# A change to a kernel

A Trainium2 kernel in Tile for eight cores. Each change is traced through the code before it is run; then its result is given, and at the end why.

## The inputs

From the reference program:

~~~python
kernel_name = 'mk_conv_seq_d2_conv_nchw512_r2_33354e'
~~~

The reference program's inputs, by name, type and shape, before any split over the cores:

~~~text
x: bfloat16 [8, 256, 32, 32]
L0_conv_Wq: bfloat16 [32, 256]
L0_conv_bq: bfloat16 [32]
L0_conv_Wk: bfloat16 [32, 256]
L0_conv_bk: bfloat16 [32]
L0_conv_Wv: bfloat16 [256, 256]
L0_conv_bv: bfloat16 [256]
L0_conv_gamma: bfloat16 [1]
L1_conv_norm_w: bfloat16 [256]
L1_conv_norm_b: bfloat16 [256]
L1_conv_q_w: bfloat16 [256, 256]
L1_conv_q_b: bfloat16 [256]
L1_conv_k_w: bfloat16 [256, 256]
L1_conv_k_b: bfloat16 [256]
L1_conv_v_w: bfloat16 [256, 256]
L1_conv_v_b: bfloat16 [256]
L1_conv_proj_w: bfloat16 [256, 256]
L1_conv_proj_b: bfloat16 [256]
~~~

## The kernel

This version passes the check below.

~~~python
from contextlib import ExitStack
import ml_dtypes
import numpy as np
from concourse import mybir
from concourse.kernels.custom_comms.operand import get_peer_info
from concourse.libnrt import ArmIdentity
BF = mybir.dt.bfloat16
F32 = mybir.dt.float32
AF = mybir.ActivationFunctionType
ALU = mybir.AluOpType
AX = mybir.AxisListType
EPS = 1e-5
def input_shard_spec():
    return {"x": (("core_a", "core_b", "hbm"), None, None, None)}
def _consts():
    c = np.zeros((128, 256), np.float32)
    c[:, 0:128] = np.eye(128)
    c[:, 128:256] = np.kron(np.eye(16), np.ones((8, 8))) / 8192.0
    return c.astype(ml_dtypes.bfloat16)
def _chip(arm):
    base = int(arm) // 8 * 8
    return [ArmIdentity(base + k, n=256) for k in range(8)]
def kernel(tc, ins, outs):
    nc = tc.nc
    out = outs[0]
    ins = {n: t[tuple(slice(None) for _ in t.shape)] for n, t in ins.items()}
    POOL, SP = mybir.EngineType.Pool, mybir.EngineType.SP
    ENG = {mybir.EngineType.PE, mybir.EngineType.Activation, mybir.EngineType.DVE, mybir.EngineType.Pool, mybir.EngineType.SP}
    V, S, T, G = nc.vector, nc.scalar, nc.tensor, nc.gpsimd
    cdram = nc.inline_tensor(_consts(), name="consts")
    col = lambda ap: ap.rearrange("(k p) -> p k", p=128)
    with (
        tc.sbuf_pool(name="const", bufs=1) as cp,
        tc.sbuf_pool(name="work", bufs=2) as wp,
        tc.psum_pool(name="ps", bufs=2) as pp,
        tc.manual_schedule(engines=ENG),
        ExitStack() as stack,
    ):
        big = lambda name: pp.tile([128, 2, 512], F32, name=name, tag="big", bufs=3)
        one = lambda name: pp.tile([128, 512], F32, name=name, tag="one", bufs=2)
        wqk = cp.tile([32, 512], BF, name="wqk")
        rep = cp.tile([32, 2, 64], BF, name="rep")
        bq = cp.tile([32, 1], BF, name="bq")
        cst = cp.tile([128, 256], BF, name="cst")
        xb = cp.tile([128, 2, 1024], BF, name="xb")
        wvT = cp.tile([128, 2, 256], BF, name="wvT")
        qw = cp.tile([128, 2, 256], BF, name="qw")
        kw = cp.tile([128, 2, 256], BF, name="kw")
        vw = cp.tile([128, 2, 256], BF, name="vw")
        pwT = cp.tile([128, 2, 256], BF, name="pwT")
        gam = cp.tile([128, 1], BF, name="gam")
        cols = cp.tile([128, 6, 2], BF, name="cols")
        xv = ins["x"].rearrange("b (k p) h w -> p (b k) (h w)", p=128)
        wrow = lambda n: ins[n].rearrange("(k p) c -> p k c", p=128)
        nc.sync.dma_start(out=wqk[:, 256:512], in_=ins["L0_conv_Wk"])
        nc.gpsimd.dma_start(out=wqk[:, 0:256], in_=ins["L0_conv_Wq"])
        for lo, hi in ((0, 256), (256, 512), (512, 1024)):
            nc.sync.dma_start(out=xb[:, :, lo:hi], in_=xv[:, :, lo:hi])
        nc.gpsimd.dma_start(out=bq[:], in_=ins["L0_conv_bq"].unsqueeze(1))
        G.memset(rep[:], 1.0)
        G.affine_select(out=rep[:], in_=rep[:], pattern=[[0, 2], [-1, 64]], compare_op=ALU.is_equal, fill=0.0, base=0, channel_multiplier=1)
        rep = rep[:].rearrange("p a b -> p (a b)")
        nc.sync.dma_start_transpose(out=wvT[:], in_=ins["L0_conv_Wv"])
        CH = [(k, lo, 256) for k in range(2) for lo in range(0, 1024, 256)]
        NCH = len(CH)
        fin = [cp.tile([128, w], BF, name=f"fin{c}") for c, (_, _, w) in enumerate(CH)]
        recv = [cp.tile([128, 8, w], BF, name=f"recv{c}") for c, (_, _, w) in enumerate(CH)]
        ov = out.rearrange("b (k p) h w -> p b k (h w)", p=128)
        PT = [cp.tile([128, 8, 128], BF, name=f"pt{t}") for t in range(8)]
        nc.gpsimd.dma_start(out=gam[:], in_=ins["L0_conv_gamma"].unsqueeze(0).to_broadcast([128, 1]))
        for j, n in enumerate(("L0_conv_bv", "L1_conv_norm_w", "L1_conv_norm_b", "L1_conv_q_b", "L1_conv_v_b", "L1_conv_proj_b")):
            nc.gpsimd.dma_start(out=cols[:, j, :], in_=col(ins[n]))
        for t, n in ((qw, "L1_conv_q_w"), (kw, "L1_conv_k_w"), (vw, "L1_conv_v_w")):
            nc.sync.dma_start(out=t[:], in_=wrow(n))
        nc.sync.dma_start(out=cst[:], in_=cdram[:])
        nc.sync.dma_start_transpose(out=pwT[:], in_=ins["L1_conv_proj_w"])
        BV, NW, NB, QB, VB, PB = range(6)
        ident = cst[:, 0:128]
        warm = cp.tile([128, 512], BF, name="warm")
        half = cp.tile([128, 2], F32, name="half")
        vT = cp.tile([128, 8, 256], BF, name="vT")
        V.memset(warm[:], 0.0)
        V.memset(half[:], -0.5)
        ones = cp.tile([128, 128], BF, name="ones")
        V.memset(ones[:], 1.0)
        def heat(n, w=512, dst=None):
            pw_ = one("heat") if dst is None else dst
            for _ in range(n):
                T.matmul(pw_[:, 0:w], warm[:, 0:128], warm[:, 0:w], start=True, stop=True)
        heat(5)
        w2 = cp.tile([128, 4, 128], BF, name="w2")
        bb0 = cp.tile([128, 1], F32, name="bb0")
        pqa, pk0, pk1 = big("pqa"), big("pk0"), big("pk1")
        psh = pk1[:, 1, :]
        psk, psq = one("psk"), one("psq")
        for k in range(2):
            T.matmul(psk[:, k * 128:(k + 1) * 128], wqk[:, 256 + k * 128:256 + (k + 1) * 128], rep, start=True, stop=True)
        heat(2, 352, dst=psh)
        V.tensor_copy(w2[:, 2:4, :], psk[:, 0:256].rearrange("p (a b) -> p a b", a=2))
        for k in range(2):
            T.matmul(psq[:, k * 128:(k + 1) * 128], wqk[:, k * 128:(k + 1) * 128], rep, start=True, stop=True)
        S.copy(w2[:, 0:2, :], psq[:, 0:256].rearrange("p (a b) -> p a b", a=2))
        q4 = cp.tile([128, 1024], BF, name="q4")
        k4 = cp.tile([128, 1024], BF, name="k4")
        def project(dst, wi, lo, hi):
            for k in range(2):
                T.matmul(dst, w2[:, wi + k, :], xb[:, k, lo:hi], start=k == 0, stop=k == 1)
        project(pk0[:, 0, 0:256], 2, 0, 256)
        T.matmul(psh[:, 0:1], rep, bq[:], start=True, stop=True)
        V.tensor_copy(bb0[:], psh[:, 0:1])
        project(pk0[:, 0, 256:512], 2, 256, 512)
        project(pk1[:, 0, :], 2, 512, 1024)
        project(pqa[:, 0, 0:128], 0, 0, 128)
        pqb = one("pqb")
        project(pqb[:, 0:384], 0, 128, 512)
        V.tensor_copy(k4[:, 0:512], pk0[:, 0, :])
        S.copy(k4[:, 512:1024], pk1[:, 0, :])
        V.tensor_scalar(q4[:, 0:128], pqa[:, 0, 0:128], bb0[:], None, ALU.add)
        V.tensor_scalar(q4[:, 128:512], pqb[:, 0:384], bb0[:], None, ALU.add)
        x1 = cp.tile([128, 2, 1024], BF, name="x1")
        negm = cp.tile([128, 8], F32, name="negm")
        s0 = cp.tile([128, 8], F32, name="s0")
        r0 = cp.tile([128, 8], F32, name="r0")
        sums = cp.tile([128, 5, 2, 2], F32, name="sums")
        gamf = cp.tile([128, 1], F32, name="gamf")
        gbv = cp.tile([128, 2], F32, name="gbv")
        gm = cp.tile([128, 128], F32, name="gm")
        dg = cp.tile([128, 8, 128], BF, name="dg")
        xg = cp.tile([128, 2, 256], F32, name="xg")
        rbs = cp.tile([128, 1024], F32, name="rbs")
        E, P, A = {}, {}, {}
        tl = lambda t: slice(t * 128, (t + 1) * 128)
        def scores0(t):
            E[t] = big(f"e{t}")
            for h in range(2):
                r = 64 * h
                T.matmul(E[t][:, h, :], q4[r:r + 64, tl(t)], k4[r:r + 64, h * 512:(h + 1) * 512], start=True, stop=True)
        def rowmax0(t):
            V.tensor_reduce(negm[:, t:t + 1], E[t][:], AX.XY, ALU.max, negate=True)
        def exp0(t):
            P[t] = wp.tile([128, 1024], BF, name=f"p{t}", tag="p", bufs=8)
            S.activation(P[t][:], E[t][:].rearrange("p a b -> p (a b)"), AF.Exp, bias=negm[:, t:t + 1], accum_out=s0[:, t:t + 1])
        def recip0(lo, hi):
            V.reciprocal(r0[:, lo:hi], s0[:, lo:hi])
            for t in range(lo, hi):
                if t == 7:
                    V.tensor_scalar(dg[:, t, :], ident, r0[:, t:t + 1], gamf[:], ALU.mult, ALU.mult)
                    continue
                G.tensor_scalar(dg[:, t, :], ident, r0[:, t:t + 1], gamf[:], ALU.mult, ALU.mult)
        def trans0(t):
            nc.sync.dma_start_transpose(out=PT[t][:], in_=P[t][:])
        def spread0(t):
            if t == 0:
                A["rb"] = big("rb")
            T.matmul(A["rb"][:, t // 4, (t % 4) * 128:(t % 4 + 1) * 128], ones[:], dg[:, t, :], start=True, stop=True)
        def av0(t, ks=(0, 1)):
            c, a = (t // 2, t % 2) if t < 6 else (t - 3, 0)
            if a == 0 and c > 0:
                A[c] = big(f"a{c}")[:, 0, :] if c == 2 else one(f"a{c}")[:]
            for k in ks:
                o = k * 256 + a * 128
                for j in range(8):
                    T.matmul(A[c][:, o:o + 128], vT[:, j, k * 128:(k + 1) * 128], PT[t][:, j, :], start=j == 0, stop=j == 7)
        COL = (0, 256, 512, 768, 896)
        def scaled0(c, w):
            tmp = wp.tile([128, 2, 256], F32, name="tmp", tag="tmp", bufs=4)
            V.tensor_tensor(tmp[:, :, 0:w], A[c].rearrange("p (k i) -> p k i", k=2)[:, :, 0:w],
                            rbs[:, COL[c]:COL[c] + w].unsqueeze(1).to_broadcast([128, 2, w]), ALU.mult)
            return tmp
        def resid0(c, w):
            cs = slice(COL[c], COL[c] + w)
            tmp = scaled0(c, w)
            for k in range(2):
                V.scalar_tensor_tensor(x1[:, k, cs], tmp[:, k, 0:w], gbv[:, k:k + 1], xb[:, k, cs],
                                       ALU.add, ALU.add, accum_out=sums[:, c, k, 0:1])
        def square0(c, w):
            cs = slice(COL[c], COL[c] + w)
            sq = wp.tile([128, 256], BF, name="sq", tag="sq")
            for k in range(2):
                S.activation(sq[:, 0:w], x1[:, k, cs], AF.Square, accum_out=sums[:, c, k, 1:2])
        def resid0_pool(step):
            if step == 0:
                A["tmp"] = scaled0(0, 256)
                G.tensor_tensor(x1[:, :, 0:256], A["tmp"][:], xg[:], ALU.add)
            else:
                junk = wp.tile([128, 256], BF, name="junk", tag="junk")
                for k in range(2):
                    S.activation(junk[:], x1[:, k, 0:256], AF.Identity, accum_out=sums[:, 0, k, 0:1])
        def square0_last():
            sq = wp.tile([128, 256], BF, name="sq", tag="sq")
            S.activation(sq[:, 0:128], x1[:, 0, 896:1024], AF.Square, accum_out=sums[:, 4, 0, 1:2])
            sq2 = wp.tile([128, 256], BF, name="sq2", tag="sq2")
            V.scalar_tensor_tensor(sq2[:, 0:128], x1[:, 1, 896:1024], 1.0, x1[:, 1, 896:1024], ALU.mult, ALU.mult, accum_out=sums[:, 4, 1, 1:2])
        PV = {}
        def vals0(jp):
            PV[jp] = one("pv")
            for a in range(2):
                j = jp * 2 + a
                for k in range(2):
                    T.matmul(PV[jp][:, a * 256:(a + 1) * 256], xb[:, k, tl(j)], wvT[:, k, :], start=k == 0, stop=k == 1)
        def vals0_out(jp):
            dst, src = vT[:, jp * 2:jp * 2 + 2, :], PV[jp][:].rearrange("p (a b) -> p a b", a=2)
            if jp == 2:
                V.tensor_copy(dst, src)
            else:
                S.copy(dst, src)
        m1 = cp.tile([128, 2, 256], BF, name="m1")
        wpv = cp.tile([128, 2, 256], BF, name="wpv")
        u0 = cp.tile([128, 2], F32, name="u0")
        pbf = cp.tile([128, 2], F32, name="pbf")
        sp2 = lambda ap: ap.rearrange("p (a b) -> p a b", a=2)
        PW = []
        def prep_mm():
            pa, pb = big("pm1"), big("pm2")
            for k in range(2):
                for o in range(2):
                    T.matmul(pa[:, 0, k * 256:(k + 1) * 256], qw[:, o, k * 128:(k + 1) * 128], kw[:, o, :], start=o == 0, stop=o == 1)
            for k in range(2):
                for m in range(2):
                    T.matmul(pb[:, 0, k * 256:(k + 1) * 256], vw[:, m, k * 128:(k + 1) * 128], pwT[:, m, :], start=m == 0, stop=m == 1)
            for k in range(2):
                for o in range(2):
                    T.matmul(pb[:, 1, k:k + 1], kw[:, o, k * 128:(k + 1) * 128], cols[:, QB, o:o + 1], start=o == 0, stop=o == 1)
            PW.extend((pa, pb))
        G.tensor_copy(gamf[:], gam[:])
        vals0(0)
        scores0(0)
        rowmax0(0)
        vals0(1)
        scores0(1)
        pqc = one("pqc")
        project(pqc[:], 0, 512, 1024)
        scores0(2)
        rowmax0(1)
        vals0_out(0)
        vals0_out(1)
        exp0(0)
        trans0(0)
        S.activation(q4[:, 512:1024], pqc[:], AF.Identity, bias=bb0[:])
        G.tensor_copy(gm[:], cst[:, 128:256])
        rowmax0(2)
        vals0(2)
        vals0_out(2)
        scores0(3)
        vals0(3)
        exp0(1)
        trans0(1)
        vals0_out(3)
        for n in range(2, 8):
            exp0(n)
            trans0(n)
            if n == 3:
                av0(0, (0,))
            if n + 2 < 8:
                scores0(n + 2)
            if n < 7:
                rowmax0(n + 1)
            if n == 2:
                A[0] = one("a0")[:]
                heat(2, dst=A[0])
                G.tensor_scalar(gbv[:], cols[:, BV, :], gamf[:], None, ALU.mult)
                G.tensor_copy(pbf[:], cols[:, PB, :])
                for k in range(2):
                    G.tensor_scalar(xg[:, k, :], xb[:, k, 0:256], 1.0, gbv[:, k:k + 1], ALU.mult, ALU.add)
            if n == 3:
                av0(0, (1,))
            if n > 3:
                av0(n - 3)
            if n == 4:
                recip0(0, 4)
            if n == 5:
                for t in range(4):
                    spread0(t)
        recip0(4, 7)
        V.tensor_copy(rbs[:, 0:512], A["rb"][:, 0, :])
        resid0_pool(0)
        recip0(7, 8)
        for t in range(4, 8):
            spread0(t)
        S.copy(rbs[:, 512:1024], A["rb"][:, 1, :])
        av0(5)
        resid0(1, 256)
        resid0_pool(1)
        square0(0, 256)
        square0(1, 256)
        av0(6)
        resid0(2, 256)
        square0(2, 256)
        av0(7)
        resid0(3, 128)
        square0(3, 128)
        resid0(4, 128)
        square0_last()
        pg = one("pg")
        tot = cp.tile([128, 2, 2], F32, name="tot")
        nwn = cp.tile([128, 2], F32, name="nwn")
        G.tensor_scalar(nwn[:], cols[:, NW, :], -1.0, None, ALU.mult)
        G.tensor_tensor(tot[:], sums[:, 0], sums[:, 1], ALU.add)
        G.tensor_scalar(tot[:, :, 1:2], tot[:, :, 1:2], 1024.0 * EPS, None, ALU.add)
        G.tensor_tensor(tot[:], tot[:], sums[:, 2], ALU.add)
        pgm = lambda src, a, z: T.matmul(pg[:, 0:4], gm[:], src, start=a, stop=z)
        prep_mm()
        V.tensor_scalar(m1[:], sp2(PW[0][:, 0, :]), 1.0 / 16.0, None, ALU.mult)
        pbr = one("pbr")[:, 0:256]
        pgm(tot[:], True, False)
        pgm(sums[:, 3], False, False)
        pgm(sums[:, 4], False, True)
        pgv = pg[:, 0:4].rearrange("p (k s) -> p k s", k=2)
        msq = cp.tile([128, 2], F32, name="msq")
        nvar = cp.tile([128, 2], F32, name="nvar")
        rstd = cp.tile([128, 2], F32, name="rstd")
        ga = cp.tile([128, 2], F32, name="ga")
        gb = cp.tile([128, 2], BF, name="gb")
        gbh = cp.tile([128, 2], F32, name="gbh")
        uu = cp.tile([128, 2], F32, name="uu")
        uug = cp.tile([128, 2], F32, name="uug")
        ma = cp.tile([128, 2, 256], BF, name="ma")
        va = cp.tile([128, 2, 256], BF, name="va")
        brow = cp.tile([128, 256], BF, name="brow")
        g2 = cp.tile([128, 2, 1024], BF, name="g2")
        hb = big("pub")
        pub = hb[:, 1, 0:2]
        for m in range(2):
            T.matmul(pbr, cols[:, VB, m:m + 1].to_broadcast([128, 128]), pwT[:, m, :], start=m == 0, stop=False)
        heat(6, dst=hb[:, 0, :])
        mean = cp.tile([128, 2], F32, name="mean")
        S.activation(msq[:], pgv[:, :, 0], AF.Square)
        S.copy(mean[:], pgv[:, :, 0])
        S.copy(wpv[:], sp2(PW[1][:, 0, :]))
        S.mul(u0[:], PW[1][:, 1, 0:2], 1.0 / 16.0)
        for k in range(2):
            V.tensor_scalar(nvar[:, k:k + 1], pgv[:, k, 1:2], msq[:, k:k + 1], EPS, ALU.subtract, ALU.max)
        G.tensor_tensor(gbh[:], mean[:], nwn[:], ALU.mult)
        G.tensor_tensor(rstd[:], nvar[:], half[:], ALU.pow)
        V.tensor_mul(ga[:], rstd[:], cols[:, NW, :])
        G.tensor_tensor(gbh[:], gbh[:], rstd[:], ALU.mult)
        G.tensor_tensor(gb[:], gbh[:], cols[:, NB, :], ALU.add)
        for kk in range(2):
            for k in range(2):
                V.tensor_scalar(ma[:, k, kk * 128:(kk + 1) * 128], m1[:, k, kk * 128:(kk + 1) * 128], ga[:, k:k + 1], None, ALU.mult)
        cc = stack.enter_context(tc.collective(replica_groups=[list(range(8))], shared_outs=[r[:] for r in recv], sems=NCH))
        vr = cp.tile([128, 8, 256], BF, name="vr")
        vs = cp.tile([128, 8, 256], BF, name="vs")
        pall = cp.tile([128, 8, 1024], BF, name="pall")
        s1 = cp.tile([128, 8], F32, name="s1")
        r1 = cp.tile([128, 8], F32, name="r1")
        nm = cp.tile([128, 8], F32, name="nm")
        F = {}
        def gmm(h, kk, alloc):
            f = alloc(f"g2p{h}{kk}")
            F[h, kk] = f = f[:, 0, :] if alloc is big else f[:]
            for k in range(2):
                T.matmul(f, ma[:, k, kk * 128:(kk + 1) * 128], x1[:, k, h * 512:(h + 1) * 512], start=k == 0, stop=k == 1)
        def gev(h, kk, lo, hi):
            hs = slice(h * 512 + lo, h * 512 + hi)
            if kk == 0:
                V.tensor_scalar(g2[:, 0, hs], F[h, 0][:, lo:hi], uu[:, 0:1], ga[:, 0:1], ALU.add, ALU.mult)
            else:
                S.activation(g2[:, 1, hs], F[h, 1][:, lo:hi], AF.Identity, scale=ga[:, 1:2], bias=uug[:, 1:2])
        vraw = cp.tile([128, 4, 256], BF, name="vraw")
        def values1(j, off=0, fresh=True):
            if fresh:
                PV[j] = one(f"pv1{j}")
            else:
                PV[j] = PV[j - 1]
            for k in range(2):
                T.matmul(PV[j][:, off:off + 256], x1[:, k, tl(j)], va[:, k, :], start=k == 0, stop=k == 1)
        def values1_out(j):
            S.copy(vraw[:, j, :], PV[j][:, 0:256])
            G.tensor_tensor(vr[:, j, :], vraw[:, j, :], brow[:], ALU.add)
        E1 = {}
        def scores1(t):
            E1[t] = big(f"f{t}")
            for h in range(2):
                for k in range(2):
                    T.matmul(E1[t][:, h, :], g2[:, k, tl(t)], x1[:, k, h * 512:(h + 1) * 512], start=k == 0, stop=k == 1)
        def rowmax1(t):
            V.tensor_reduce(nm[:, t:t + 1], E1[t][:], AX.XY, ALU.max, negate=True)
        def exp1(t):
            S.activation(pall[:, t, :], E1[t][:].rearrange("p a b -> p (a b)"), AF.Exp, bias=nm[:, t:t + 1], accum_out=s1[:, t:t + 1])
        PO = {}
        def av_start(c):
            k, lo, w = CH[c]
            PO[c] = big(f"po{c}")[:, 0, 0:w]
            T.matmul(PO[c], ident, x1[:, k, lo:lo + w], start=True, stop=False)
        def av_mm(c, t):
            k, lo, w = CH[c]
            T.matmul(PO[c], vs[:, t, k * 128:(k + 1) * 128], pall[:, t, lo:lo + w], start=False, stop=t == 7)
        def finish(c):
            k = CH[c][0]
            if c % 2 == 0:
                S.activation(fin[c][:], PO[c], AF.Identity, bias=pbf[:, k:k + 1])
            else:
                V.tensor_scalar(fin[c][:], PO[c], pbf[:, k:k + 1], None, ALU.add)
        for k in range(2):
            for o in range(2):
                T.matmul(pub[:, k:k + 1], m1[:, o, k * 128:(k + 1) * 128], gb[:, o:o + 1], start=o == 0, stop=o == 1)
        gmm(0, 0, big)
        V.tensor_add(uu[:], pub, u0[:])
        V.tensor_mul(uug[:], uu[:], ga[:])
        gmm(0, 1, one)
        for kk in range(2):
            gev(0, kk, 0, 128)
        gmm(1, 0, big)
        for kk in range(2):
            gev(0, kk, 128, 512)
        gev(1, 0, 0, 512)
        for k in range(2):
            V.tensor_scalar(va[:, k, :], wpv[:, k, :], ga[:, k:k + 1], None, ALU.mult)
        scores1(0)
        for k in range(2):
            T.matmul(pbr, gb[:, k:k + 1].to_broadcast([128, 128]), wpv[:, k, :], start=False, stop=k == 1)
        gmm(1, 1, one)
        gev(1, 1, 0, 512)
        rowmax1(0)
        scores1(1)
        values1(0)
        scores1(2)
        rowmax1(1)
        exp1(0)
        S.copy(brow[:], pbr)
        values1_out(0)
        scores1(3)
        values1(1)
        for t in range(1, 8):
            if t + 1 < 8:
                rowmax1(t + 1)
            exp1(t)
            if t in (2, 3, 4):
                values1_out(t - 1)
            if t == 5:
                V.reciprocal(r1[:, 0:4], s1[:, 0:4])
                for u in range(4):
                    G.tensor_scalar(vs[:, u, :], vr[:, u, :], r1[:, u:u + 1], 1.0, ALU.mult, ALU.mult)
            if t + 3 < 8:
                scores1(t + 3)
                if t < 3:
                    values1(t + 1)
        bro2 = brow[:].unsqueeze(1).to_broadcast([128, 2, 256])
        for j in range(4, 8):
            values1(j, j % 2 * 256, j % 2 == 0)
        for c in range(2):
            av_start(c)
            for t in range(4):
                av_mm(c, t)
        V.tensor_tensor(vr[:, 4:6, :], sp2(PV[4][:]), bro2, ALU.add)
        V.reciprocal(r1[:, 4:7], s1[:, 4:7])
        for t in (4, 5):
            G.tensor_scalar(vs[:, t, :], vr[:, t, :], r1[:, t:t + 1], 1.0, ALU.mult, ALU.mult)
        V.tensor_tensor(vr[:, 6:8, :], sp2(PV[6][:]), bro2, ALU.add)
        V.reciprocal(r1[:, 7:8], s1[:, 7:8])
        for t in (6, 7):
            V.tensor_scalar(vs[:, t, :], vr[:, t, :], r1[:, t:t + 1], None, ALU.mult)
        for c in range(2):
            for t in (4, 6, 5, 7):
                av_mm(c, t)
        def own(c):
            k, lo, w = CH[c]
            nc.scalar.dma_start(out=ov[:, 0, k, lo:lo + w], in_=fin[c][:])
        for c in range(2):
            finish(c)
            own(c)
        for c in range(2, NCH):
            av_start(c)
            for t in range(8):
                av_mm(c, t)
            finish(c)
            own(c)
        for arm in tc.SwitchCoreId([POOL, SP], n=256):
            me = arm.logical % 8
            chip = _chip(arm)
            if me == 0:
                cc.wait_entry_barrier(synchronizes=[recv[0][:]])
                inc = sum(bin(get_peer_info(a.pa, arm.pa).peer_dma_mask).count("1") for a in chip if a.logical != arm.logical)
                def remote(c):
                    k, lo, w = CH[c]
                    cc.wait_inc(cc.sems[c], inc, acquire=[recv[c][:]])
                    nc.sync.dma_start(out=ov[:, 1:8, k, lo:lo + w], in_=recv[c][:, 1:8, :])
                for c in range(NCH):
                    remote(c)
            else:
                dst = next(a for a in chip if a.logical == arm.logical - me).pa
                info = get_peer_info(arm.pa, dst)
                for c in range(NCH):
                    cc.remote_dma(recv[c][:, me, :], fin[c][:], remote_sem=cc.sems[c], pid=info.peer_pid,
                                  routing_id=info.peer_routing_id, dma_engine_mask=info.peer_dma_mask)
~~~

## The check

Each version is built for the chip and then run in the instruction-level simulator with its race detector on. The run must end, and the outputs must be finite and agree with the reference within bounds. A version can fail by a data race, a semaphore race, a deadlock, NaN or inf, wrong values, a read of memory that it has not written, or a refusal by the build. The simulator fills memory that was never written with NaN and refuses most reads of bytes that still belong to an earlier tile. Tile gives a tile its slot at its first write; tiles of one tag take their slots in the order in which the code first writes them, while other ready work may be reordered; a deadlock over slots is found when the kernel is built.

## Change 1, to the kernel above

~~~diff
--- before.py
+++ after.py
@@ -38,6 +38,7 @@
     ):
         big = lambda name: pp.tile([128, 2, 512], F32, name=name, tag="big", bufs=3)
         one = lambda name: pp.tile([128, 512], F32, name=name, tag="one", bufs=2)
+        nc.scalar.preload_act_table_set("natural_log_exp_and_others")
         wqk = cp.tile([32, 512], BF, name="wqk")
         rep = cp.tile([32, 2, 64], BF, name="rep")
         bq = cp.tile([32, 1], BF, name="bq")
@@ -77,10 +78,8 @@
         BV, NW, NB, QB, VB, PB = range(6)
         ident = cst[:, 0:128]
         warm = cp.tile([128, 512], BF, name="warm")
-        half = cp.tile([128, 2], F32, name="half")
         vT = cp.tile([128, 8, 256], BF, name="vT")
         V.memset(warm[:], 0.0)
-        V.memset(half[:], -0.5)
         ones = cp.tile([128, 128], BF, name="ones")
         V.memset(ones[:], 1.0)
         def heat(n, w=512, dst=None):
@@ -99,6 +98,8 @@
         V.tensor_copy(w2[:, 2:4, :], psk[:, 0:256].rearrange("p (a b) -> p a b", a=2))
         for k in range(2):
             T.matmul(psq[:, k * 128:(k + 1) * 128], wqk[:, k * 128:(k + 1) * 128], rep, start=True, stop=True)
+        T.matmul(psh[:, 0:1], rep, bq[:], start=True, stop=True)
+        V.tensor_copy(bb0[:], psh[:, 0:1])
         S.copy(w2[:, 0:2, :], psq[:, 0:256].rearrange("p (a b) -> p a b", a=2))
         q4 = cp.tile([128, 1024], BF, name="q4")
         k4 = cp.tile([128, 1024], BF, name="k4")
@@ -106,8 +107,6 @@
             for k in range(2):
                 T.matmul(dst, w2[:, wi + k, :], xb[:, k, lo:hi], start=k == 0, stop=k == 1)
         project(pk0[:, 0, 0:256], 2, 0, 256)
-        T.matmul(psh[:, 0:1], rep, bq[:], start=True, stop=True)
-        V.tensor_copy(bb0[:], psh[:, 0:1])
         project(pk0[:, 0, 256:512], 2, 256, 512)
         project(pk1[:, 0, :], 2, 512, 1024)
         project(pqa[:, 0, 0:128], 0, 0, 128)
@@ -294,6 +293,10 @@
         pg = one("pg")
         tot = cp.tile([128, 2, 2], F32, name="tot")
         nwn = cp.tile([128, 2], F32, name="nwn")
+        nw = cp.tile([128, 2], F32, name="nw")
+        lnv = cp.tile([128, 2], F32, name="lnv")
+        m1w = cp.tile([128, 2, 256], BF, name="m1w")
+        G.tensor_copy(nw[:], cols[:, NW, :])
         G.tensor_scalar(nwn[:], cols[:, NW, :], -1.0, None, ALU.mult)
         G.tensor_tensor(tot[:], sums[:, 0], sums[:, 1], ALU.add)
         G.tensor_scalar(tot[:, :, 1:2], tot[:, :, 1:2], 1024.0 * EPS, None, ALU.add)
@@ -301,6 +304,8 @@
         pgm = lambda src, a, z: T.matmul(pg[:, 0:4], gm[:], src, start=a, stop=z)
         prep_mm()
         V.tensor_scalar(m1[:], sp2(PW[0][:, 0, :]), 1.0 / 16.0, None, ALU.mult)
+        S.copy(wpv[:], sp2(PW[1][:, 0, :]))
+        S.mul(u0[:], PW[1][:, 1, 0:2], 1.0 / 16.0)
         pbr = one("pbr")[:, 0:256]
         pgm(tot[:], True, False)
         pgm(sums[:, 3], False, False)
@@ -324,20 +329,22 @@
             T.matmul(pbr, cols[:, VB, m:m + 1].to_broadcast([128, 128]), pwT[:, m, :], start=m == 0, stop=False)
         heat(6, dst=hb[:, 0, :])
         mean = cp.tile([128, 2], F32, name="mean")
-        S.activation(msq[:], pgv[:, :, 0], AF.Square)
         S.copy(mean[:], pgv[:, :, 0])
-        S.copy(wpv[:], sp2(PW[1][:, 0, :]))
-        S.mul(u0[:], PW[1][:, 1, 0:2], 1.0 / 16.0)
-        for k in range(2):
-            V.tensor_scalar(nvar[:, k:k + 1], pgv[:, k, 1:2], msq[:, k:k + 1], EPS, ALU.subtract, ALU.max)
+        V.tensor_tensor(msq[:], pgv[:, :, 0], pgv[:, :, 0], ALU.mult)
+        V.tensor_tensor(nvar[:], pgv[:, :, 1], msq[:], ALU.subtract)
+        V.tensor_scalar(nvar[:], nvar[:], EPS, None, ALU.max)
+        for k in range(2):
+            V.tensor_scalar(m1w[:, k, :], m1[:, k, :], nw[:, k:k + 1], None, ALU.mult)
         G.tensor_tensor(gbh[:], mean[:], nwn[:], ALU.mult)
-        G.tensor_tensor(rstd[:], nvar[:], half[:], ALU.pow)
-        V.tensor_mul(ga[:], rstd[:], cols[:, NW, :])
+        S.activation(lnv[:], nvar[:], AF.Ln)
+        S.activation(rstd[:], lnv[:], AF.Exp, scale=-0.5)
+        for k in range(2):
+            V.tensor_scalar(ma[:, k, 0:128], m1w[:, k, 0:128], rstd[:, k:k + 1], None, ALU.mult)
+        for k in range(2):
+            S.mul(ma[:, k, 128:256], m1w[:, k, 128:256], rstd[:, k:k + 1])
         G.tensor_tensor(gbh[:], gbh[:], rstd[:], ALU.mult)
         G.tensor_tensor(gb[:], gbh[:], cols[:, NB, :], ALU.add)
-        for kk in range(2):
-            for k in range(2):
-                V.tensor_scalar(ma[:, k, kk * 128:(kk + 1) * 128], m1[:, k, kk * 128:(kk + 1) * 128], ga[:, k:k + 1], None, ALU.mult)
+        V.tensor_mul(ga[:], rstd[:], nw[:])
         cc = stack.enter_context(tc.collective(replica_groups=[list(range(8))], shared_outs=[r[:] for r in recv], sems=NCH))
         vr = cp.tile([128, 8, 256], BF, name="vr")
         vs = cp.tile([128, 8, 256], BF, name="vs")
~~~

### Trace

1. The hunks, in order.
 - (a) A call `nc.scalar.preload_act_table_set("natural_log_exp_and_others")` is put first on the ScalarE stream.
 - (b) `half` and its memset go.
 - (c) The bias matmul into `psh[:, 0:1]` and the copy to `bb0` move ahead of `S.copy(w2[:, 0:2, :], ...)`; their old place inside the `project` calls goes.
 - (d) New tiles are `nw` [128,2] F32, `lnv` [128,2] F32 and `m1w` [128,2,256] BF; `nw` is filled by GpSimd.
 - (e) The evacuations `wpv` and `u0` from `PW[1]` move ahead of `pbr`.
 - (f) `msq`, `nvar`, `rstd`, `ma` and `ga` are computed by new instructions on VectorE and ScalarE. No pool tag, semaphore or collective line changes.

2. Hunk (a): does the set hold what the kernel needs? It uses Exp, Square, Identity, Copy and now Ln. The Trainium skill's page on ScalarE activation LUTs gives this set both exp and ln, and says cheap functions such as copy and identity are in every set. It also says that a back-end pass puts a load before any activation that needs one, so a function outside the set costs time and gives no wrong value. The body of the preload method is not printed, so nothing is concluded about its signature.

3. Hunk (b): is `half` read anywhere else? Its only reader was `G.tensor_tensor(rstd[:], nvar[:], half[:], ALU.pow)`, and that line is removed too. No dangling name remains.

4. Hunk (c): who has written the moved operands? `rep` comes from the GpSimd memset and `affine_select`, and is already used by the `psk` matmuls. `bq` is filled by a GpSimd-issued DMA before any PE line. `psh = pk1[:, 1, :]` is written first by `heat(2, 352, dst=psh)`, before the new matmul in PE order. That matmul has `start=True` over column 0, so it overwrites the heat result there.
 Does the move reorder slot takes? `pk1` already gets its slot at the heat call, and the `big` order stays pk1, then pk0, pqa. The later `project(pk1[:, 0, :], ...)` writes the other bank of that tile, so its `first_mm` does not touch bank 1.
 `bb0` is written on VectorE before its readers, the two `tensor_scalar` lines into `q4` and the later `S.activation(q4[:, 512:1024], ...)`. PE now waits on `bq` a little earlier, and that DMA depends on no compute. No cycle arises.

5. Hunk (d): `nw` is 8 bytes per partition, `lnv` 8, `m1w` 1024, and `half` gave back 8, so the growth is small. `nw` is written by `G.tensor_copy(nw[:], cols[:, NW, :])`, SBUF to SBUF, before the `m1w` loop and `V.tensor_mul(ga[:], rstd[:], nw[:])`. These are legal for GpSimd.

6. Hunk (e): are `PW[1]` bytes ready? `prep_mm()` stands above the two moved lines, and it writes `pb[:, 0, 0:512]` and `pb[:, 1, 0:2]` with closed groups. The copies read exactly those bytes. Could the earlier reads block a slot? `pm1` and `pm2` are `big` tiles followed by `pub` and then `g2p00`. Reading `pm2` earlier can only release it sooner. ScalarE waits only on PE work that precedes `pbr`, so no circular wait is made.

7. Hunk (f), first half: the operands of each new VectorE line. `pg = one("pg")` is a PSUM tile, and `pgv = pg[:, 0:4].rearrange("p (k s) -> p k s", k=2)` is a view of it. The new line is `V.tensor_tensor(msq[:], pgv[:, :, 0], pgv[:, :, 0], ALU.mult)`. Its shapes are [128,2], [128,2] and [128,2], with a step of 2 words, which agree. Is the placement legal?
 Both tensor inputs are PSUM operands. The Trainium skill's PSUM page allows a VectorE instruction at most one tensor input from PSUM, and warns that given two, the chip reads the second as zeros and reports no error.

8. Does an exemption close this? Pointer scalars do not count, but `pgv[:, :, 0]` is given twice as a full [128,2] tensor, with no scalar among the inputs. The match instruction pairs are not in play. Naming the same address twice is not listed as an exemption either. The removed code kept the rule: `S.activation(msq[:], pgv[:, :, 0], AF.Square)` takes one PSUM input, and the removed VectorE subtraction took `msq` as a pointer scalar in SBUF. The earlier VectorE square, `V.scalar_tensor_tensor(sq2[:, 0:128], x1[...], 1.0, x1[...])`, has both inputs in SBUF. The suspicion stands: this operand pair is one the hardware does not allow.

9. If the instruction were let through with chip behaviour, `msq` would be 0 and `nvar` would be the mean square, without the mean subtracted. How far that moves the output depends on the group means of `x1`, which are not printed. This would be a finite value error of uncertain size.

10. The rest of hunk (f). `V.tensor_tensor(nvar[:], pgv[:, :, 1], msq[:], ALU.subtract)` has one PSUM input and one SBUF input, which is legal. The clamp by `EPS` runs in place after it, so Ln sees at least 1e-5 and no NaN comes from it. Exp with `scale=-0.5` of ln(v) gives v to the power -1/2, the old pow.
 `m1w` reads `m1`, written earlier on VectorE. `ma` halves 0:128 and 128:256 are split over VectorE and ScalarE, each for k = 0 and 1, so all 512 columns are written before `gmm`. The product m1·nw·rstd equals the old m1·ga, with one more bf16 rounding.
 `S.mul` takes a [128,1] fp32 pointer in SBUF, which ScalarE accepts as scale. `ga` is now written after `gb`, yet before `gev`, `uug` and `va`. `mean` on ScalarE and `msq` on VectorE read the same bank; Tile serializes same-bank pairs of two engines.

11. Weighing: slots, ordering, initialisation and the Ln/Exp algebra all close. The one surviving fault is the two-PSUM-input `tensor_tensor` for `msq`, present on every schedule and visible when the instruction is built. The forecast is a refusal of that operand pair. Next in likelihood is a pass, should the pair go unchecked and be modelled plainly or the lost mean be too small to matter; wrong values come behind that.

Verdict before the run: the build refuses it (chance of passing: 32 in 100).

### Result

The version was refused by the build.

~~~text
AssertionError: tensor_tensor: in0 and in1 cannot both be in PSUM; an instruction reads at most one non-scalar input from PSUM (copy one to SBUF first)
~~~

## Trying a fix

Steps 7 and 8 found it: `in0` and `in1` in the message are the two `pgv[:, :, 0]` operands of the `msq` line, both in `pg`. One must come from SBUF; `mean` already holds that column in F32. No other printed `tensor_tensor` repeats the slip.

~~~diff
--- before.py
+++ after.py
@@ -331,5 +331,5 @@
         mean = cp.tile([128, 2], F32, name="mean")
         S.copy(mean[:], pgv[:, :, 0])
-        V.tensor_tensor(msq[:], pgv[:, :, 0], pgv[:, :, 0], ALU.mult)
+        V.tensor_tensor(msq[:], mean[:], mean[:], ALU.mult)
         V.tensor_tensor(nvar[:], pgv[:, :, 1], msq[:], ALU.subtract)
         V.tensor_scalar(nvar[:], nvar[:], EPS, None, ALU.max)
~~~

`S.copy(mean[:], pgv[:, :, 0])` stands just above, so `msq` squares the same F32 values from SBUF, and VectorE waits for that copy, which depends on nothing VectorE does later. No tile or slot is added. The `nvar` line keeps a single PSUM input. The refusal may have hidden faults in what lies below it: the Ln and Exp pair, `S.mul` with a [128,1] operand, and the extra bf16 rounding in `m1w`. These look sound, so a pass is likely. Chance of passing: 86 in 100.

The patched version passed the check.

The pass confirms that squaring `mean` in SBUF satisfies the operand rule and that the rest of the change builds and agrees with the reference within bounds; the patched version was not run on a chip. The patch cures the fault. The square now waits for ScalarE's copy through `mean`; both `pgv` reads lie in the bank of `pg`, so Tile would have serialized the two engines there in any case. Replacing only one of the two `pgv[:, :, 0]` inputs by `mean[:]` would also meet the rule. No hunk was tested alone.

## Why change 1 failed

A VectorE instruction may take at most one non-scalar input from PSUM. The builder asserts this, and the Trainium skill's PSUM page states it for VectorE; two inputs that name the same bytes are no exception. Before the change, `S.activation(msq[:], pgv[:, :, 0], AF.Square)` read one PSUM tensor on ScalarE, and the VectorE subtraction took `msq` as a scalar in SBUF.

On a chip. The build refuses this version, so no program exists and nothing reaches a chip.

The trace in hindsight. Steps 7 and 8 decided it, and both hold: both inputs were traced to `pg`, and the exemptions were tested and ruled out.

The result settles that this pair is refused at the build, so the value error weighed in step 9 was never run. The patched version's pass supports the set change, the moved bias matmul and the Ln/Exp form together in the simulator. Step 2 left the signature of the unprinted preload method open; the patched version makes the same call and passes.

To carry over. When a square or product moves from ScalarE to a VectorE `tensor_tensor` on a PSUM view, check the memory of both tensor inputs: at most one may be in PSUM, even when both name the same bytes.
